# A change to a kernel

A Trainium2 kernel in Tile for eight cores. Each change is traced through the code before it is run; then its result is given, and at the end why.

## The inputs

From the reference program:

~~~python
kernel_name = 'mk_audio_tower_d1_tok_audfeat2048_r4_aa2db9'
~~~

The reference program's inputs, by name, type and shape, before any split over the cores:

~~~text
x: bfloat16 [64, 750, 1]
L0_tok_W: bfloat16 [512, 128]
L0_tok_b: bfloat16 [512]
L0_attn_Wq: bfloat16 [512, 512]
L0_attn_Wk: bfloat16 [512, 512]
L0_attn_Wv: bfloat16 [512, 512]
L0_attn_Wo: bfloat16 [512, 512]
L0_ffn_w_gate_up: bfloat16 [4096, 512]
L0_ffn_w_down: bfloat16 [512, 2048]
~~~

## The kernel

This version passes the check below.

~~~python
import math
import ml_dtypes
import numpy as np
import concourse.bass as bass
from concourse import mybir
from concourse.libnrt import get_dma_mask_from_physical, logical_to_physical_core_id
BF = mybir.dt.bfloat16
F32 = mybir.dt.float32
ACTF = mybir.ActivationFunctionType
ALU = mybir.AluOpType
AX = mybir.AxisListType
ET = mybir.EngineType
NB, NT, D, H, DH = 8, 10, 512, 16, 32
TOK = NB * NT
SR = 104
def input_shard_spec():
    return {
        "x": (("core_a", "core_b", "hbm"), None, None),
        "L0_ffn_w_down": (None, ("core_b", "hbm")),
    }
class Cols:
    def __init__(self):
        self.n, self.parts = 0, []
    def add(self, a):
        full = np.zeros((128, a.shape[1]), np.float32)
        full[: a.shape[0]] = a
        self.parts.append(full)
        s = slice(self.n, self.n + a.shape[1])
        self.n += a.shape[1]
        return s
    def data(self):
        return np.concatenate(self.parts, 1)
def _tables():
    inv = 1.0 / 10000.0 ** (np.arange(0, DH, 2, dtype=np.float64) / DH)
    ang = np.arange(NT, dtype=np.float64)[:, None] * inv[None, :]
    cos = np.concatenate([np.cos(ang), np.cos(ang)], 1).T
    sin = np.concatenate([np.sin(ang), -np.sin(ang)], 1).T
    sc = 1.0 / math.sqrt(DH)
    row_h = np.full(128, -1)
    row_q = np.zeros(128, int)
    for hh in range(2):
        for h in range(4):
            for q in range(NT):
                row_h[hh * 64 + h * NT + q] = hh * 4 + h
                row_q[hh * 64 + h * NT + q] = q
    k = np.arange(NT)
    f, b, s = Cols(), Cols(), Cols()
    C = {}
    C["ropeq"] = f.add(np.tile(np.concatenate([cos, sin], 1) * sc, (4, 1)))
    C["ropek"] = f.add(np.tile(np.concatenate([cos, sin], 1), (4, 1)))
    C["nband"] = b.add(np.where(np.abs(row_q[:SR, None] - k[None, :]) <= 1, 0.0, -1e30))
    C["same"] = b.add(((row_h[:SR, None] == row_h[None, :SR]) & (row_h[:SR, None] >= 0)).astype(float))
    C["tieb"] = s.add(np.tile(-4e-6 * k, NB)[None, :])
    sel = np.zeros((NT, SR))
    for p in range(SR):
        if row_h[p] >= 0:
            sel[row_q[p], p] = 1.0
    C["sel"] = s.add(sel)
    caus = np.where(k[None, :] <= np.arange(NT)[:, None], 0.0, -1e30)
    C["caus"] = s.add(np.tile(caus, (1, NB)))
    bm = np.zeros((TOK, TOK))
    for p in range(TOK):
        bm[p, p // NT * NT : p // NT * NT + NT] = 1.0
    C["bmask"] = b.add(bm)
    return C, f.data(), b.data()[:SR], s.data()[:NT]
def kernel(tc, ins, outs):
    with (
        tc.sbuf_pool(name="sb", bufs=1) as sb,
        tc.psum_pool(name="ps", bufs=1) as ps,
        tc.manual_schedule(engines={ET.PE, ET.Activation, ET.DVE, ET.Pool, ET.SP}),
    ):
        _body(tc, ins, outs, sb, ps)
def _body(tc, ins, outs, sb, ps):
    nc = tc.nc
    G = [list(range(8))]
    QN = 4
    NI = 2048 // QN // 128
    NP = QN - 1
    SH = TOK // 2
    C, fnp, bnp, snp = _tables()
    ftab_d = nc.inline_tensor(fnp, name="ftab")
    stab_d = nc.inline_tensor(snp.astype(ml_dtypes.bfloat16), name="stab")
    btab_d = nc.inline_tensor(bnp.astype(ml_dtypes.bfloat16), name="btab")
    pat = sb.tile([TOK, 128], BF, name="pat")
    xa = ins["x"][:, :, :]
    zeros = sb.tile([128, 512], BF, name="zeros")
    nc.vector.memset(zeros[:], 0.0)
    bcol = sb.tile([128, 4], BF, name="bcol")
    nc.scalar.dma_start(out=bcol[:], in_=ins["L0_tok_b"][:].rearrange("(c p) -> p c", p=128))
    nc.gpsimd.dma_start(out=pat[:], in_=bass.AP(xa.tensor, 0, [[750, NB], [64, NT], [1, 128]]))
    identt = sb.tile([128, 128], BF, name="identt")
    nc.gpsimd.memset(identt[:], 0.0)
    nc.gpsimd.affine_select(
        out=identt[:], in_=identt[:], compare_op=ALU.not_equal, fill=1.0, base=0, pattern=[[-1, 128]], channel_multiplier=1
    )
    ident = identt[:]
    ftab = sb.tile([128, fnp.shape[1]], F32, name="ftab_s")
    nc.gpsimd.dma_start(out=ftab[:], in_=ftab_d[:, :])
    def load_T(name, src):
        rows, cols = src.shape
        t = sb.tile([128, cols // 128, rows], BF, name=name)
        nc.sync.dma_start_transpose(out=t[:], in_=src)
        return t
    def load(name, src):
        t = sb.tile([128, src.shape[0] // 128, src.shape[1]], BF, name=name)
        nc.scalar.dma_start(out=t[:], in_=src.rearrange("(r p) i -> p r i", p=128))
        return t
    wtok = load_T("wtok", ins["L0_tok_W"][:, :])
    wq1n = load("wq1n", ins["L0_attn_Wq"][256:512, :])
    wq = [load_T("wq0", ins["L0_attn_Wq"][0:256, :]), sb.tile([128, 4, 256], BF, name="wq1")]
    wk = [load_T(f"wk{a}", ins["L0_attn_Wk"][a * 256 : a * 256 + 256, :]) for a in range(2)]
    won = sb.tile([128, 4, D], BF, name="won")
    for r in range(2):
        nc.sync.dma_start(
            out=won[:, 2 * r : 2 * r + 2],
            in_=ins["L0_attn_Wo"][256 * r : 256 * r + 256, :].rearrange("(r p) i -> p r i", p=128),
        )
    wv = load_T("wv", ins["L0_attn_Wv"][:, :])
    wgu = ins["L0_ffn_w_gate_up"]
    wg = sb.tile([128, 4, NI * 128], BF, name="wg")
    wu = sb.tile([128, 4, NI * 128], BF, name="wu")
    wdn = sb.tile([128, 4, NI * 128], BF, name="wdn")
    wdr = ins["L0_ffn_w_down"][:, :].rearrange("(r p) i -> p r i", p=128)
    def load_wd(hf):
        nc.sync.dma_start(out=wdn[:, 2 * hf : 2 * hf + 2], in_=wdr[:, 2 * hf : 2 * hf + 2])
    for arm in tc.SwitchCoreId([ET.SP], n=256):
        g0 = arm.logical % QN * (NI * 128)
        load_wd(0)
        load_wd(1)
        nc.sync.dma_start_transpose(out=wg[:], in_=wgu[g0 : g0 + NI * 128, :])
        nc.sync.dma_start_transpose(out=wu[:], in_=wgu[2048 + g0 : 2048 + g0 + NI * 128, :])
    ones = sb.tile([128, 128], BF, name="ones")
    nc.vector.memset(ones[:], 1.0)
    eps = sb.tile([128, 1], F32, name="eps")
    nc.vector.memset(eps[:], 1e-5)
    tiny = sb.tile([1, 2], F32, name="tiny")
    nc.vector.memset(tiny[:], 0.0)
    nc.scalar.preload_act_table_set("natural_log_exp_and_others")
    negd = sb.tile([128, 1], BF, name="negd")
    nc.vector.memset(negd[:], -1.0 / D)
    qb = [sb.tile([128, 2, NB, 4, NT], BF, name=f"qb{a}") for a in range(2)]
    every = sb.tile([SH, 2, 2, 8, 256], BF, name="every")
    for a in range(2):
        nc.gpsimd.memset(qb[a][:], 0.0)
    stab = sb.tile([NT, snp.shape[1]], BF, name="stab_s")
    nc.gpsimd.dma_start(out=stab[:], in_=stab_d[:, :])
    btab = sb.tile([SR, bnp.shape[1]], BF, name="btab_s")
    bmask = btab[0:TOK, C["bmask"]]
    nband = btab[0:SR, C["nband"]]
    tieb = stab[0:1, C["tieb"]]
    xp = sb.tile([128, NP, 4, TOK], BF, name="xp")
    rsp = sb.tile([128, NP, TOK], F32, name="rsp")
    yp = sb.tile([NP * SH, 2, 2, 256], BF, name="yp")
    sel3 = sb.tile([NP * SH, SH], BF, name="sel3")
    nc.gpsimd.tensor_tensor(sel3[:], ident[0 : NP * SH, 0:SH], ident[0 : NP * SH, SH : 2 * SH], ALU.add)
    nc.gpsimd.tensor_tensor(sel3[:], sel3[:], ident[0 : NP * SH, 2 * SH : 3 * SH], ALU.add)
    nc.gpsimd.dma_start(out=btab[:], in_=btab_d[:, :])
    def acc4(name):
        return ps.tile([128, 2, 2, TOK], F32, name=name, tag="mm", bufs=4)
    r0 = ps.tile([TOK, D], F32, name="r0", tag="r", bufs=1)
    def warm(n, cols=320):
        for _ in range(n):
            nc.tensor.matmul(r0[:, 0:cols], lhsT=zeros[:, 0:TOK], rhs=zeros[:, 0:cols], start=True, stop=True)
    wqt = [ps.tile([128, 2, 256], BF, name=f"wqt{i}", tag="mm", bufs=4) for i in range(2)]
    qa, ka = [acc4("q0"), acc4("q1")], [acc4("k0"), acc4("k1")]
    warm(9)
    pt_ps = ps.tile([128, TOK], BF, name="pt_ps", tag="sm", bufs=2)
    nc.tensor.transpose(pt_ps[:], pat[:], ident[0:TOK, 0:TOK])
    warm(1)
    ws = [sb.tile([128, 1], F32, name=f"ws{i}") for i in range(2)]
    wjunk = sb.tile([128, 256], BF, name="wjunk")
    nc.scalar.activation(wjunk[:], wtok[:, 0, 0:256], ACTF.Copy, accum_out=ws[0][:])
    nc.vector.tensor_reduce(out=ws[1][:], in_=wtok[:, 0, 256:512], axis=AX.X, op=ALU.add)
    pT = sb.tile([128, TOK], BF, name="pT")
    nc.scalar.copy(pT[:], pt_ps[:])
    wneg = sb.tile([128, 128], BF, name="wneg")
    nc.vector.scalar_tensor_tensor(
        wneg[:], ws[0][:].broadcast_to([128, 128]), ws[1][:], negd[:].broadcast_to([128, 128]), ALU.add, ALU.mult
    )
    bs_ps = ps.tile([128, 4], F32, name="bs_ps", tag="sm", bufs=2)
    nc.tensor.matmul(bs_ps[:], lhsT=ones[:], rhs=bcol[:], start=True, stop=True)
    bs = sb.tile([128, 1], F32, name="bs")
    nc.vector.tensor_reduce(out=bs[:], in_=bs_ps[:], axis=AX.X, op=ALU.add)
    bcc = sb.tile([128, 4], F32, name="bcc")
    nc.vector.scalar_tensor_tensor(bcc[:], bs[:].broadcast_to([128, 4]), -1.0 / D, bcol[:], ALU.mult, ALU.add)
    def token_T(accs, stop):
        for m in range(4):
            nc.tensor.matmul(
                accs[m // 2][:, m % 2, :],
                lhsT=wtok[:, 0, m * 128 : (m + 1) * 128],
                rhs=pT[:],
                start=(m % 2 == 0),
                stop=False,
                skip_group_check=True,
            )
        for acc in accs:
            nc.tensor.matmul(
                acc[:],
                lhsT=wneg[:],
                rhs=pT[:].unsqueeze(1).broadcast_to([128, 2, TOK]),
                start=False,
                stop=stop,
                skip_group_check=True,
            )
    def rstd(sq, name):
        ss = ps.tile([128, TOK], F32, name=name + "_ss", tag="sm", bufs=2)
        for c in range(4):
            nc.tensor.matmul(ss[:], lhsT=ones[:], rhs=sq[:, c, :], start=(c == 0), stop=(c == 3))
        lv = sb.tile([128, TOK], F32, name=name + "_lv")
        nc.scalar.activation(lv[:], ss[:], ACTF.Ln, scale=1.0 / D, bias=eps[:])
        rs = sb.tile([128, TOK], F32, name=name + "_rs")
        nc.scalar.activation(rs[:], lv[:], ACTF.Exp, scale=-0.5)
        return rs, lv
    hT = [ps.tile([128, 2, TOK], F32, name=f"hT{i}", tag=("h", "sm")[i], bufs=(1, 2)[i]) for i in range(2)]
    token_T(hT, True)
    sq1 = sb.tile([128, 4, TOK], BF, name="sq1")
    xT = sb.tile([128, 4, TOK], BF, name="xT")
    vcopy, scopy = nc.vector.tensor_copy, nc.scalar.copy
    for i in range(2):
        s_ = slice(2 * i, 2 * i + 2)
        nc.vector.tensor_tensor(
            xT[:, s_], hT[i][:], bcc[:, s_].unsqueeze(2).broadcast_to([128, 2, TOK]), ALU.add
        )
    nc.scalar.activation(sq1[:, 0:2], xT[:, 0:2], ACTF.Square)
    nc.vector.tensor_tensor(sq1[:, 2:4], xT[:, 2:4], xT[:, 2:4], ALU.mult)
    for i in range(2):
        for c in range(2):
            for r in range(2):
                n = 2 * i + c
                nc.tensor.transpose(
                    wqt[i][:, c, r * 128 : (r + 1) * 128], wq1n[:, r, n * 128 : (n + 1) * 128], ident
                )
    scopy(wq[1][:, 0:2], wqt[0][:])
    rs1, _ = rstd(sq1, "l1")
    perm = sb.tile([128, 128], BF, name="perm")
    for h in range(2):
        nc.gpsimd.tensor_copy(
            perm[:].rearrange("p (h t d) -> p h t d", t=2, d=16)[:, :, h, :],
            ident.rearrange("p (h t d) -> p h t d", t=2, d=16)[:, :, 1 - h, :],
        )
    def proj(acc, w):
        for m in range(2):
            for c in range(4):
                nc.tensor.matmul(
                    acc[:, 0, m, :], lhsT=w[:, c, m * 128 : m * 128 + 128], rhs=xT[:, c, :], start=(c == 0), stop=(c == 3)
                )
    def rope_tab(eng, tab):
        t = sb.tile([128, 2, NB, NT], F32, name=tab + "_t")
        eng.tensor_tensor(
            t[:],
            ftab[:, C[tab]].rearrange("p (i q) -> p i q", i=2).unsqueeze(2).broadcast_to([128, 2, NB, NT]),
            rs1[:].rearrange("p (b q) -> p b q", b=NB).unsqueeze(1).broadcast_to([128, 2, NB, NT]),
            ALU.mult,
        )
        return t[:].rearrange("p i b q -> p i (b q)").unsqueeze(2).broadcast_to([128, 2, 2, TOK])
    def rope_mul(src, tb, name, eng=nc.vector):
        t = sb.tile([128, 2, 2, TOK], BF, name=name)
        eng.tensor_tensor(t[:], src.unsqueeze(1).broadcast_to([128, 2, 2, TOK]), tb, ALU.mult)
        return t
    def rope_add(acc, t, ps_=slice(0, 128)):
        for i, l_ in enumerate((ident, perm[:])):
            nc.tensor.matmul(acc, lhsT=l_[:, ps_], rhs=t[:, i], start=(i == 0), stop=(i == 1))
    def spread(a, src, copy, gs_):
        for g in gs_:
            gs = slice(32 * g, 32 * g + 32)
            copy(
                qb[a][gs].rearrange("p m b h q -> p (m b) h q")[:, :, g, :],
                src[gs].rearrange("p m (b q) -> p (m b) q", q=NT),
            )
    kT = [sb.tile([128, 2, NB, NT], BF, name=f"kT{a}") for a in range(2)]
    def keys(a, copy):
        copy(kT[a][:].rearrange("p m b q -> p m (b q)"), ka[a][:, 1])
    proj(qa[0], wq[0])
    vcopy(wq[1][:, 2:4], wqt[1][:])
    ropeq = rope_tab(nc.vector, "ropeq")
    ropek = rope_tab(nc.vector, "ropek")
    t0 = rope_mul(qa[0][:, 0], ropeq, "qt0")
    proj(qa[1], wq[1])
    q1s = sb.tile([128, 2, TOK], F32, name="q1s")
    scopy(q1s[:], qa[1][:, 0])
    t1 = rope_mul(q1s[:], ropeq, "qt1", nc.gpsimd)
    proj(ka[0], wk[0])
    proj(ka[1], wk[1])
    rope_add(qa[0][:, 1], t0)
    spread(0, qa[0][:, 1], scopy, range(4))
    t = rope_mul(ka[0][:, 0], ropek, "kt0")
    q1b = ps.tile([128, 2, TOK], F32, name="q1b", tag="h", bufs=1)
    rope_add(ka[0][:, 1], t)
    rope_add(qa[1][0:96, 1], t1, slice(0, 96))
    rope_add(q1b[96:128], t1, slice(96, 128))
    t = rope_mul(ka[1][:, 0], ropek, "kt1")
    keys(0, vcopy)
    spread(1, qa[1][:, 1], scopy, (0, 1, 2))
    spread(1, q1b[:], vcopy, (3,))
    rc1 = sb.tile([TOK, 1], F32, name="rc1")
    nc.scalar.dma_start(out=rc1[:], in_=rs1[0:1, :])
    sel = stab[0:NT, C["sel"]]
    caus = stab[0:NT, C["caus"]]
    bd = sb.tile([128, 4, 128], BF, name="bd")
    bneg = sb.tile([1, 1], F32, name="bneg")
    nc.gpsimd.tensor_scalar(bneg[:], bs[0:1, :], -1.0 / D, None, ALU.mult)
    same = sb.tile([SR, SR], F32, name="same")
    nc.gpsimd.tensor_copy(same[:], btab[0:SR, C["same"]])
    nc.gpsimd.tensor_tensor(
        bd[:],
        ident.unsqueeze(1).broadcast_to([128, 4, 128]),
        bcc[:].unsqueeze(2).broadcast_to([128, 4, 128]),
        ALU.mult,
    )
    scs = [ps.tile([SR, NB, NT], F32, name=f"sc{a}", tag="sm", bufs=2) for a in range(2)]
    for a in range(2):
        nc.tensor.matmul(
            scs[a][:].rearrange("p b k -> p (b k)"), lhsT=sel, rhs=caus, start=True, stop=False, skip_group_check=True
        )
    rope_add(ka[1][:, 1], t)
    keys(1, vcopy)
    def scores(a):
        for m in range(2):
            for b in range(NB):
                nc.tensor.matmul(
                    scs[a][m * 64 : m * 64 + 40, b, :],
                    lhsT=qb[a][:, m, b].rearrange("p h q -> p (h q)"),
                    rhs=kT[a][:, m, b, :],
                    start=False,
                    stop=(m == 1 and b == NB - 1),
                    skip_group_check=True,
                )
    scores(0)
    woc = sb.tile([128, 4, D], BF, name="woc")
    wt = []
    wmp = ps.tile([128, 4], F32, name="wmp", tag="h", bufs=1)
    def wo_turn(c, rs_=range(4)):
        if rs_[0] == 0:
            wt.append(ps.tile([128, D], BF, name=f"wt{c}", tag="mm", bufs=4))
        for r in rs_:
            nc.tensor.transpose(wt[c][:, r * 128 : (r + 1) * 128], won[:, r, c * 128 : (c + 1) * 128], ident)
    wo_turn(0, (0, 1))
    scores(1)
    wo_turn(0, (2, 3))
    wo_turn(1)
    for c in range(4):
        for r in range(4):
            nc.tensor.matmul(
                wmp[:, c : c + 1], lhsT=won[:, r, c * 128 : (c + 1) * 128], rhs=negd[:], start=(r == 0), stop=(r == 3)
            )
    wo_turn(2)
    def bc8(t):
        return t[:].unsqueeze(2).broadcast_to([SR, NB, NT])
    def two(shape, name, dt=F32):
        return [sb.tile(shape, dt, name=f"{name}{a}") for a in range(2)]
    SM, FU = [SR, NB], [SR, NB, NT]
    def softmax_a(src, name, after, edt=F32, mid=None):
        mx, sh, e = two(SM, name + "m"), two(FU, name + "s"), two(FU, name + "e", edt)
        for a in range(2):
            nc.vector.tensor_reduce(out=mx[a][:], in_=src[a][:], axis=AX.X, op=ALU.max)
            if mid and not a:
                mid()
            nc.vector.tensor_tensor(sh[a][:], src[a][:], bc8(mx[a]), ALU.subtract)
            nc.scalar.activation(e[a][:], sh[a][:], ACTF.Exp)
            after(a, sh[a])
        return sh, e
    def softmax_b(e, name, odt, after, mid=None):
        dn, rc, p = two(SM, name + "d"), two(SM, name + "r"), two(FU, name + "p", odt)
        def total(a):
            nc.vector.tensor_reduce(out=dn[a][:], in_=e[a][:], axis=AX.X, op=ALU.add)
        def inverse(a):
            nc.vector.reciprocal(rc[a][:], dn[a][:])
        def scale(a):
            nc.vector.tensor_tensor(p[a][:], e[a][:], bc8(rc[a]), ALU.mult)
            after(a, p[a])
        total(0)
        if mid:
            mid()
        inverse(0)
        total(1)
        scale(0)
        inverse(1)
        scale(1)
        return p
    s2 = two(FU, "s2")
    def band(a, sh):
        nc.gpsimd.tensor_tensor(s2[a][:], sh[:], nband.unsqueeze(1).broadcast_to(FU), ALU.add)
    s1, e1 = softmax_a(scs, "a", band)
    nc.gpsimd.remote_dma_hostgen_rebase()
    v = sb.tile([TOK, D], BF, name="v")
    v_ps = ps.tile([TOK, D], F32, name="v_ps", tag="r", bufs=1)
    def values(cs):
        for c in cs:
            nc.tensor.matmul(v_ps[:], lhsT=xT[:, c, :], rhs=wv[:, c, :], start=(c == 0), stop=(c == 3))
    def col_sum(a, p):
        tsf = tss[a][:].rearrange("p b k -> p (b k)")
        nc.tensor.matmul(tsf, lhsT=same[:], rhs=p[:].rearrange("p b k -> p (b k)"), start=False, stop=True)
        values(((), (1, 2, 3))[a])
    tss = [ps.tile(FU, F32, name=f"ts{a}", tag="sm", bufs=2) for a in range(2)]
    for a in range(2):
        nc.tensor.matmul(
            tss[a][:].rearrange("p b k -> p (b k)"), lhsT=ones[0:1, 0:SR], rhs=tieb, start=True, stop=False
        )
    values((0,))
    p1 = softmax_b(e1, "a", F32, col_sum)
    wo_turn(3)
    wmn = sb.tile([128, 4], F32, name="wmn")
    nc.scalar.copy(wmn[:], wmp[:])
    woneg = sb.tile([128, 4], BF, name="woneg")
    nc.scalar.copy(woneg[:], wmp[:])
    def wo_out(c):
        nc.scalar.activation(woc[:, c, :], wt[c][:], ACTF.Identity, bias=wmn[:, c : c + 1])
    for c in range(3):
        wo_out(c)
    nc.gpsimd.tensor_copy(rsp[0:1, 0, 0:1], p1[0][0:1, 0, 0:1])
    at = [ps.tile([128, 2, TOK], F32, name="at0", tag="mm", bufs=4)]
    h2 = [ps.tile([128, 2, TOK], F32, name=f"h2{i}", tag=("h", "mm")[i], bufs=(1, 4)[i]) for i in range(2)]
    token_T(h2, False)
    for m in range(4):
        nc.tensor.matmul(
            h2[m // 2][:, m % 2, :], lhsT=bd[:, m, :], rhs=ones[:, 0:TOK], start=False, stop=False, skip_group_check=True
        )
    wd = sb.tile([128, NI, D], BF, name="wd")
    wdt = [None, None]
    wdt[0] = ps.tile([128, 2, D], BF, name="wdt0", tag="mm", bufs=4)
    at.append(ps.tile([128, 1, TOK], F32, name="at1", tag="mm", bufs=4))
    wdt[1] = ps.tile([128, 2, D], BF, name="wdt1", tag="r", bufs=1)
    def wd_out(i, t):
        (nc.scalar.copy if i else nc.vector.tensor_copy)(wd[:, 2 * i + t], wdt[i][:, t])
    def wd_turn(i, rs_=range(4)):
        for r in rs_:
            for t in range(2):
                c = 2 * i + t
                nc.tensor.transpose(
                    wdt[i][:, t, r * 128 : (r + 1) * 128], wdn[:, r, c * 128 : (c + 1) * 128], ident
                )
    wd_turn(0, (0, 1))
    mx = two(SM, "hm")
    hot = two(FU, "hot", mybir.dt.uint8)
    def top(a):
        nc.vector.tensor_reduce(out=mx[a][:], in_=tss[a][:], axis=AX.X, op=ALU.max)
    def is_top(a):
        nc.vector.tensor_tensor(hot[a][:], tss[a][:], bc8(mx[a]), ALU.is_ge)
    def keep(a):
        nc.vector.copy_predicated(s2[a][:], hot[a][:], s1[a][:])
    top(0)
    is_top(0)
    top(1)
    keep(0)
    is_top(1)
    _, e2 = softmax_a(s2, "c", lambda a, *_: None, BF, lambda: keep(1))
    nc.scalar.copy(v[:], v_ps[:])
    bmr = sb.tile([TOK, TOK], BF, name="bmr")
    aT = sb.tile([128, 4, TOK], BF, name="aT")
    bm = bmr[:].unsqueeze(1).broadcast_to([TOK, 4, TOK]).rearrange("p h (b q) -> p h b q", b=NB)
    tp = [ps.tile([TOK, SR], BF, name=f"tp{a}", tag="sm", bufs=2) for a in range(2)]
    tps = [sb.tile([TOK, SR], BF, name=f"tps{a}") for a in range(2)]
    def turn(a, p):
        nc.tensor.transpose(tp[a][:], p[:].rearrange("p b k -> p (b k)"), ident[0:SR, 0:SR])
        if a == 0:
            wd_turn(0, (2, 3))
    softmax_b(
        e2, "c", BF, turn, lambda: nc.vector.tensor_scalar(bmr[:], bmask, rc1[:], None, ALU.mult)
    )
    wd_turn(1, (0, 1, 3))
    nc.vector.tensor_copy(tps[0][:], tp[0][:])
    nc.scalar.copy(tps[1][:], tp[1][:])
    wo_out(3)
    at.append(ps.tile([128, 1, TOK], F32, name="at2", tag="sm", bufs=2))
    for m in range(4):
        a, mm, ai = m // 2, m % 2, max(m - 1, 0)
        pb = sb.tile([TOK, 4, NB, NT], BF, name=f"pb{m}")
        src = tps[a][:, mm * 64 : mm * 64 + 40].rearrange("p (h q) -> p h q", h=4)
        nc.vector.tensor_tensor(pb[:], src.unsqueeze(2).broadcast_to([TOK, 4, NB, NT]), bm, ALU.mult)
        for g in range(4):
            h = m * 4 + g
            nc.tensor.matmul(
                at[ai][32 * g : 32 * g + 32, mm if m < 2 else 0, :],
                lhsT=v[:, 32 * h : 32 * h + 32],
                rhs=pb[:, g].rearrange("p b q -> p (b q)"),
                start=True,
                stop=True,
            )
        if m == 1:
            wd_turn(1, (2,))
        if m:
            nc.scalar.copy((aT[:, 0:2], aT[:, 2:3], aT[:, 3:4])[ai], at[ai][:])
    for t in range(2):
        wd_out(0, t)
    for c in range(4):
        for m in range(4):
            nc.tensor.matmul(
                h2[m // 2][:, m % 2, :],
                lhsT=woc[:, c, m * 128 : (m + 1) * 128],
                rhs=aT[:, c, :],
                start=False,
                stop=(m % 2 == 1 and c == 3),
                skip_group_check=True,
            )
    mn = ps.tile([1, TOK], F32, name="mn", tag="sm", bufs=2)
    nc.tensor.matmul(mn[:], lhsT=wneg[:, 0:1], rhs=pT[:], start=True, stop=False)
    for c in range(4):
        nc.tensor.matmul(mn[:], lhsT=woneg[:, c : c + 1], rhs=aT[:, c, :], start=False, stop=(c == 3))
    x2 = sb.tile([128, 4, TOK], BF, name="x2")
    sq2 = sb.tile([128, 4, TOK], BF, name="sq2")
    nc.scalar.copy(x2[:, 0:2], h2[0][:])
    nc.vector.tensor_copy(x2[:, 2:4], h2[1][:])
    nc.scalar.activation(sq2[:, 0:2], h2[0][:], ACTF.Square)
    nc.vector.tensor_tensor(sq2[:, 2:4], x2[:, 2:4], x2[:, 2:4], ALU.mult)
    wd_out(1, 0)
    mrow = sb.tile([1, TOK], F32, name="mrow")
    nc.vector.tensor_scalar(mrow[:], mn[:], bneg[:], -1.0, ALU.add, ALU.mult)
    mean = sb.tile([SH, 2], F32, name="mean")
    for s in range(2):
        nc.sync.dma_start(out=mean[:, s : s + 1], in_=mrow[0:1, s * SH : s * SH + SH])
    def gate_up(w, acc, x, t0, n):
        for t in range(n):
            for c in range(4):
                nc.tensor.matmul(
                    acc[:, t],
                    lhsT=w[:, c, (t0 + t) * 128 : (t0 + t + 1) * 128],
                    rhs=x(c),
                    start=(c == 0),
                    stop=(c == 3),
                )
    def act_in(gp, rs, n, cols, name):
        gs = sb.tile([128, n, cols], F32, name=name + "_gs")
        nc.vector.tensor_tensor(gs[:], gp[:], rs.unsqueeze(1).broadcast_to([128, n, cols]), ALU.mult)
        sg = sb.tile([128, n, cols], F32, name=name + "_sg")
        nc.scalar.activation(sg[:], gs[:], ACTF.Silu)
        return sg
    def act_out(sg, up, n, cols, name):
        hh = sb.tile([128, n, cols], BF, name=name + "_hh")
        nc.vector.tensor_tensor(hh[:], sg[:], up[:], ALU.mult)
        return hh
    with tc.collective(replica_groups=G, shared_outs=[xp[:], rsp[:], yp[:], every[:]], sems=13) as cc:
        s_r, s_l, *s_p = cc.sems
        s_x, s_y, s_g = s_p[:NP], s_p[NP : NP + 4], s_p[NP + 4 :]
        def arms():
            for arm in tc.SwitchCoreId([ET.Pool], n=256):
                src = int(arm) % 128
                def to(lg, arm=arm, src=src):
                    dst = logical_to_physical_core_id(lg, arm.node_id_4)
                    return dst, get_dma_mask_from_physical(src, dst), get_dma_mask_from_physical(dst, src)
                yield arm, arm.logical, to
        sent = {}
        def send(arm, to, out, in_, sem):
            dst, mask, _ = to
            cc.remote_dma(
                out, in_, remote_sem=sem, pid=dst % 8, routing_id=arm.pa.rid, dma_engine_mask=mask, local_sem=s_l
            )
            sent[int(arm)] = sent.get(int(arm), 0) + ones_in(mask)
        def ones_in(m):
            return bin(m).count("1")
        QE = 16
        for arm, lg, to in arms():
            for j in range(NP):
                assert ones_in(to(lg ^ (j + 1))[2]) == QE
                send(arm, to(lg ^ (j + 1)), xp[:, j], x2[:], s_x[j])
        gp = ps.tile([128, NI, TOK], F32, name="gp", tag="mm", bufs=4)
        up = ps.tile([128, NI, TOK], F32, name="up", tag="h", bufs=1)
        gate_up(wg, gp, lambda c: x2[:, c, :], 0, 2)
        rs2, lv2 = rstd(sq2, "l2")
        std2 = sb.tile([128, TOK], F32, name="std2")
        nc.scalar.activation(std2[:], lv2[:], ACTF.Exp, scale=0.5)
        rc2 = sb.tile([SH, 2], F32, name="rc2")
        for s in range(2):
            nc.sync.dma_start(out=rc2[:, s : s + 1], in_=rs2[0:1, s * SH : s * SH + SH])
        nc.scalar.preload_act_table_set("silu_and_others")
        gate_up(wg, gp[:, 2:4], lambda c: x2[:, c, :], 2, 2)
        gate_up(wu, up, lambda c: x2[:, c, :], 0, NI)
        for arm, lg, to in arms():
            for j in range(NP):
                send(arm, to(lg ^ (j + 1)), rsp[:, j], rs2[:], s_r)
        x2s = sb.tile([128, 4, TOK], F32, name="x2s")
        nc.gpsimd.tensor_tensor(x2s[:], x2[:], std2[:].unsqueeze(1).broadcast_to([128, 4, TOK]), ALU.mult)
        cc.wait_inc(s_r, NP * QE, acquire=[rsp[:]])
        sg = act_in(gp, rs2[:], NI, TOK, "own")
        wd_out(1, 1)
        PC = NP * TOK
        gq = [ps.tile([128, 2, PC], F32, name=f"gq{i}", tag="mm", bufs=4) for i in range(NI // 2)]
        for j in range(NP):
            cc.wait_inc(s_x[j], QE, acquire=[xp[:, j]])
            for i, js in (((0, (0,)), (1, (0,))), (), ((0, (1, 2)), (1, (1, 2))))[j]:
                for jj in js:
                    gate_up(wg, gq[i][:, :, jj * TOK : (jj + 1) * TOK], lambda c: xp[:, jj, c, :], 2 * i, 2)
        gs = [sb.tile([128, NI, NP, SH], F32, name=f"gs{s}") for s in range(2)]
        sgq = [sb.tile([128, NI, NP, SH], F32, name=f"sgq{s}") for s in range(2)]
        hq = [[sb.tile([128, 2, NP * SH], BF, name=f"hq{s}{i}") for i in range(2)] for s in range(2)]
        uq = [ps.tile([128, NI, NP * SH], F32, name=f"uq{s}", tag="mm", bufs=4) for s in range(2)]
        def gate_in(i, s):
            ts = slice(s * SH, s * SH + SH)
            nc.vector.tensor_tensor(
                gs[s][:, 2 * i : 2 * i + 2],
                gq[i][:].rearrange("p t (j s q) -> p t j s q", j=NP, s=2)[:, :, :, s],
                rsp[:, :, ts].unsqueeze(1).broadcast_to([128, 2, NP, SH]),
                ALU.mult,
            )
        for s in range(2):
            ts = slice(s * SH, s * SH + SH)
            for i in range(NI // 2):
                gate_in(i, s)
            nc.scalar.activation(sgq[s][:], gs[s][:], ACTF.Silu)
            gate_up(wu, uq[s], lambda c: xp[:, :, c, ts], 0, NI)
        for s in range(2):
            for i in range(NI // 2):
                ts = slice(2 * i, 2 * i + 2)
                nc.vector.tensor_tensor(
                    hq[s][i][:], sgq[s][:, ts].rearrange("p t j q -> p t (j q)"), uq[s][:, ts], ALU.mult
                )
            if s == 0:
                hh = act_out(sg, up, NI, TOK, "own")
        of = outs[0][:, :, :].rearrange("b n d -> (b n) d").rearrange("(r p) d -> p r d", r=8)
        pieces = [(s, f) for f in range(2) for s in range(2)]
        z = sb.tile([128, 4, TOK], BF, name="z")
        def own_start(f):
            return ps.tile([128, 2, TOK], F32, name=f"po{f}", tag="mm", bufs=4)
        def own(f, po, c):
            cs = slice((2 * f + c) * 128, (2 * f + c + 1) * 128)
            for t in range(NI):
                nc.tensor.matmul(
                    po[:, c, :], lhsT=wd[:, t, cs], rhs=hh[:, t, :], start=(t == 0), stop=(t == NI - 1)
                )
        def residual(f, po):
            fs = slice(2 * f, 2 * f + 2)
            nc.vector.tensor_tensor(z[:, fs], po[:], x2s[:, fs], ALU.add)
        ys = sb.tile([NP * SH, 2, 2, 256], BF, name="ys")
        pp = [ps.tile([NP * SH, 256], F32, name=f"pp{i}", tag="mm", bufs=4) for i in range(4)]
        def down(i, t):
            s, f = pieces[i]
            nc.tensor.matmul(
                pp[i][:],
                lhsT=hq[s][t // 2][:, t % 2],
                rhs=wd[:, t, f * 256 : f * 256 + 256],
                start=(t == 0),
                stop=(t == NI - 1),
            )
        def ready(i, copy):
            s, f = pieces[i]
            copy(ys[:, s, f], pp[i][:])
        po0 = own_start(0)
        for i, copy in enumerate((scopy, scopy, scopy, scopy)):
            for t in range(NI):
                down(i, t)
            ready(i, copy)
            if i == 0:
                for c in range(2):
                    own(0, po0, c)
                residual(0, po0)
        for arm, lg, to in arms():
            for i, (s, f) in enumerate(pieces):
                for j in range(NP):
                    js = slice(j * SH, j * SH + SH)
                    send(arm, to(lg ^ (j + 1)), yp[js, s, f], ys[js, s, f], s_y[i])
        po1 = own_start(1)
        sm = [
            [
                ps.tile([SH, 128], F32, name=f"sm{i}{k}", tag=tag, bufs={"r": 1, "h": 1, "sm": 2, "mm": 4}[tag])
                for k, tag in enumerate((("r", "h"), ("sm", "mm"), ("sm", "mm"))[i])
            ]
            for i in range(3)
        ]
        def own_rows(i):
            s, f = pieces[i]
            for c in range(2):
                nc.tensor.matmul(
                    sm[i][c][:], lhsT=z[:, 2 * f + c, s * SH : s * SH + SH], rhs=ident,
                    start=True, stop=False, skip_group_check=True,
                )
        def finish(i):
            s, f = pieces[i]
            cc.wait_inc(s_y[i], NP * QE, acquire=[yp[:, s, f]])
            rc, mean_ = rc2[:, s : s + 1], mean[:, s : s + 1]
            for k, t in enumerate(sm[i]):
                nc.tensor.matmul(
                    t[:], lhsT=sel3[:], rhs=yp[:, s, f, k * 128 : k * 128 + 128], start=False, stop=True, skip_group_check=True
                )
            for k, t in enumerate(sm[i]):
                o_ = every[:, s, f, 0, k * 128 : k * 128 + 128]
                if k:
                    nc.scalar.activation(o_, t[:], ACTF.Identity, scale=rc, bias=mean_)
                else:
                    nc.vector.tensor_scalar(o_, t[:], rc, mean_, ALU.mult, ALU.add)
        own_rows(0)
        finish(0)
        for c in range(2):
            own(1, po1, c)
        residual(1, po1)
        sm.append([ps.tile([SH, 128], F32, name=f"sm3{k}", tag="rh"[k], bufs=1) for k in range(2)])
        for i in range(1, 4):
            own_rows(i)
            finish(i)
        for arm, lg, to in arms():
            r = lg % 8
            for i, (s, f) in enumerate(pieces):
                if r:
                    send(arm, to(lg - r), every[:, s, f, r, :], every[:, s, f, 0, :], s_g[i])
                else:
                    cc.wait_inc(
                        s_g[i], sum(ones_in(to(lg + q)[2]) for q in range(1, 8)), acquire=[every[:, s, f]]
                    )
            cc.wait_inc(s_l, sent[int(arm)], block_collective=True)
        for arm in tc.SwitchCoreId([ET.SP], n=256):
            if arm.logical % 8 == 0:
                for s, f in pieces:
                    nc.sync.dma_start(
                        out=of[s * SH : s * SH + SH, :, f * 256 : f * 256 + 256], in_=every[:, s, f]
                    )
~~~

## The check

Each version is built for the chip and then run in the instruction-level simulator with its race detector on. The run must end, and the outputs must be finite and agree with the reference within bounds. A version can fail by a data race, a semaphore race, a deadlock, NaN or inf, wrong values, a read of memory that it has not written, or a refusal by the build. The simulator fills memory that was never written with NaN and refuses most reads of bytes that still belong to an earlier tile. Tile gives a tile its slot at its first write; tiles of one tag take their slots in the order in which the code first writes them, while other ready work may be reordered; a deadlock over slots is found when the kernel is built.

## Change 1, to the kernel above

~~~diff
--- before.py
+++ after.py
@@ -48,7 +48,6 @@
     C = {}
     C["ropeq"] = f.add(np.tile(np.concatenate([cos, sin], 1) * sc, (4, 1)))
     C["ropek"] = f.add(np.tile(np.concatenate([cos, sin], 1), (4, 1)))
-    C["nband"] = b.add(np.where(np.abs(row_q[:SR, None] - k[None, :]) <= 1, 0.0, -1e30))
     C["same"] = b.add(((row_h[:SR, None] == row_h[None, :SR]) & (row_h[:SR, None] >= 0)).astype(float))
     C["tieb"] = s.add(np.tile(-4e-6 * k, NB)[None, :])
     sel = np.zeros((NT, SR))
@@ -58,6 +57,10 @@
     C["sel"] = s.add(sel)
     caus = np.where(k[None, :] <= np.arange(NT)[:, None], 0.0, -1e30)
     C["caus"] = s.add(np.tile(caus, (1, NB)))
+    near = np.abs(np.arange(NT)[:, None] - k[None, :]) <= 1
+    C["apart"] = s.add(
+        np.concatenate([np.tile(np.where(near == w, caus, -1e30), (1, NB)) for w in (True, False)], 1)
+    )
     bm = np.zeros((TOK, TOK))
     for p in range(TOK):
         bm[p, p // NT * NT : p // NT * NT + NT] = 1.0
@@ -146,7 +149,6 @@
     nc.gpsimd.dma_start(out=stab[:], in_=stab_d[:, :])
     btab = sb.tile([SR, bnp.shape[1]], BF, name="btab_s")
     bmask = btab[0:TOK, C["bmask"]]
-    nband = btab[0:SR, C["nband"]]
     tieb = stab[0:1, C["tieb"]]
     xp = sb.tile([128, NP, 4, TOK], BF, name="xp")
     rsp = sb.tile([128, NP, TOK], F32, name="rsp")
@@ -312,6 +314,18 @@
         nc.tensor.matmul(
             scs[a][:].rearrange("p b k -> p (b k)"), lhsT=sel, rhs=caus, start=True, stop=False, skip_group_check=True
         )
+    apart = [ps.tile([SR, 2, NB, NT], F32, name=f"xn{a}", tag="mm", bufs=4) for a in range(2)]
+    for a in range(2):
+        nc.tensor.matmul(
+            apart[a][:].rearrange("p t b k -> p (t b k)"),
+            lhsT=sel,
+            rhs=stab[0:NT, C["apart"]],
+            start=True,
+            stop=False,
+            skip_group_check=True,
+        )
+    nident = sb.tile([128, 128], BF, name="nident")
+    nc.gpsimd.tensor_scalar(nident[:], ident, -1.0, None, ALU.mult)
     rope_add(ka[1][:, 1], t)
     keys(1, vcopy)
     def scores(a):
@@ -325,7 +339,19 @@
                     stop=(m == 1 and b == NB - 1),
                     skip_group_check=True,
                 )
+    def scores_apart(a):
+        for m in range(2):
+            for b in range(NB):
+                nc.tensor.matmul(
+                    apart[a][m * 64 : m * 64 + 40, :, b, :],
+                    lhsT=qb[a][:, m, b].rearrange("p h q -> p (h q)"),
+                    rhs=kT[a][:, m, b, :].unsqueeze(1).broadcast_to([128, 2, NT]),
+                    start=False,
+                    stop=(m == 1 and b == NB - 1),
+                    skip_group_check=True,
+                )
     scores(0)
+    scores_apart(0)
     woc = sb.tile([128, 4, D], BF, name="woc")
     wt = []
     wmp = ps.tile([128, 4], F32, name="wmp", tag="h", bufs=1)
@@ -334,53 +360,59 @@
             wt.append(ps.tile([128, D], BF, name=f"wt{c}", tag="mm", bufs=4))
         for r in rs_:
             nc.tensor.transpose(wt[c][:, r * 128 : (r + 1) * 128], won[:, r, c * 128 : (c + 1) * 128], ident)
-    wo_turn(0, (0, 1))
     scores(1)
-    wo_turn(0, (2, 3))
+    scores_apart(1)
+    wo_turn(0)
     wo_turn(1)
     for c in range(4):
         for r in range(4):
             nc.tensor.matmul(
                 wmp[:, c : c + 1], lhsT=won[:, r, c * 128 : (c + 1) * 128], rhs=negd[:], start=(r == 0), stop=(r == 3)
             )
-    wo_turn(2)
     def bc8(t):
         return t[:].unsqueeze(2).broadcast_to([SR, NB, NT])
     def two(shape, name, dt=F32):
         return [sb.tile(shape, dt, name=f"{name}{a}") for a in range(2)]
     SM, FU = [SR, NB], [SR, NB, NT]
-    def softmax_a(src, name, after, edt=F32, mid=None):
-        mx, sh, e = two(SM, name + "m"), two(FU, name + "s"), two(FU, name + "e", edt)
-        for a in range(2):
-            nc.vector.tensor_reduce(out=mx[a][:], in_=src[a][:], axis=AX.X, op=ALU.max)
-            if mid and not a:
-                mid()
-            nc.vector.tensor_tensor(sh[a][:], src[a][:], bc8(mx[a]), ALU.subtract)
-            nc.scalar.activation(e[a][:], sh[a][:], ACTF.Exp)
-            after(a, sh[a])
-        return sh, e
-    def softmax_b(e, name, odt, after, mid=None):
-        dn, rc, p = two(SM, name + "d"), two(SM, name + "r"), two(FU, name + "p", odt)
-        def total(a):
-            nc.vector.tensor_reduce(out=dn[a][:], in_=e[a][:], axis=AX.X, op=ALU.add)
-        def inverse(a):
-            nc.vector.reciprocal(rc[a][:], dn[a][:])
-        def scale(a):
-            nc.vector.tensor_tensor(p[a][:], e[a][:], bc8(rc[a]), ALU.mult)
-            after(a, p[a])
-        total(0)
-        if mid:
-            mid()
-        inverse(0)
-        total(1)
-        scale(0)
-        inverse(1)
-        scale(1)
-        return p
-    s2 = two(FU, "s2")
-    def band(a, sh):
-        nc.gpsimd.tensor_tensor(s2[a][:], sh[:], nband.unsqueeze(1).broadcast_to(FU), ALU.add)
-    s1, e1 = softmax_a(scs, "a", band)
+    def top_of(src, name):
+        t = sb.tile(SM, F32, name=name)
+        nc.vector.tensor_reduce(out=t[:], in_=src, axis=AX.X, op=ALU.max)
+        return t
+    def total_of(src, name):
+        t = sb.tile(SM, F32, name=name)
+        nc.vector.tensor_reduce(out=t[:], in_=src, axis=AX.X, op=ALU.add)
+        return t
+    def inverse_of(src, name):
+        t = sb.tile(SM, F32, name=name)
+        nc.vector.reciprocal(t[:], src[:])
+        return t
+    e1, m1, m2, x2d = two(FU, "e1"), [None, None], [None, None], [None, None]
+    eb, ez = two(FU, "eb"), two(FU, "ez")
+    def less_top(a):
+        s = sb.tile(FU, F32, name=f"as{a}")
+        nc.vector.tensor_tensor(s[:], scs[a][:], bc8(m1[a]), ALU.subtract)
+        nc.scalar.activation(e1[a][:], s[:], ACTF.Exp)
+    def apart_less_top(a):
+        x2d[a] = sb.tile([SR, 2, NB, NT], F32, name=f"xs{a}")
+        nc.vector.tensor_tensor(
+            x2d[a][:],
+            apart[a][:],
+            m2[a][:].unsqueeze(1).unsqueeze(3).broadcast_to([SR, 2, NB, NT]),
+            ALU.subtract,
+        )
+        nc.scalar.activation(eb[a][:], x2d[a][:, 0], ACTF.Exp)
+        nc.scalar.activation(ez[a][:], x2d[a][:, 1], ACTF.Exp, scale=-1.0)
+    m1[0] = top_of(scs[0][:], "m10")
+    less_top(0)
+    m1[1] = top_of(scs[1][:], "m11")
+    m2[0] = top_of(apart[0][:, 0], "m20")
+    less_top(1)
+    apart_less_top(0)
+    d1, r1 = [None, None], [None, None]
+    d1[0] = total_of(e1[0][:], "d10")
+    m2[1] = top_of(apart[1][:, 0], "m21")
+    d1[1] = total_of(e1[1][:], "d11")
+    r1[0] = inverse_of(d1[0], "r10")
     nc.gpsimd.remote_dma_hostgen_rebase()
     v = sb.tile([TOK, D], BF, name="v")
     v_ps = ps.tile([TOK, D], F32, name="v_ps", tag="r", bufs=1)
@@ -397,7 +429,27 @@
             tss[a][:].rearrange("p b k -> p (b k)"), lhsT=ones[0:1, 0:SR], rhs=tieb, start=True, stop=False
         )
     values((0,))
-    p1 = softmax_b(e1, "a", F32, col_sum)
+    p1 = two(FU, "p1")
+    def scale(a):
+        nc.vector.tensor_tensor(p1[a][:], e1[a][:], bc8(r1[a]), ALU.mult)
+        col_sum(a, p1[a])
+    r1[1] = inverse_of(d1[1], "r11")
+    scale(0)
+    scale(1)
+    apart_less_top(1)
+    wh, ebn = two(FU, "wh"), two(FU, "ebn")
+    bmr = sb.tile([TOK, TOK], BF, name="bmr")
+    def join(a, eng):
+        d2 = total_of(eb[a][:], f"d2{a}")
+        w = sb.tile(FU, F32, name=f"w{a}")
+        eng.scalar_tensor_tensor(w[:], ez[a][:], 1e30, bc8(d2), ALU.min, ALU.mult)
+        lw = sb.tile(FU, F32, name=f"lw{a}")
+        nc.scalar.activation(lw[:], w[:], ACTF.Ln, bias=1.0)
+        nc.scalar.activation(wh[a][:], lw[:], ACTF.Exp, scale=-1.0)
+        r2 = inverse_of(d2, f"r2{a}")
+        return lambda: nc.gpsimd.tensor_tensor(ebn[a][:], eb[a][:], bc8(r2), ALU.mult)
+    norm0 = join(0, nc.vector)
+    wo_turn(2)
     wo_turn(3)
     wmn = sb.tile([128, 4], F32, name="wmn")
     nc.scalar.copy(wmn[:], wmp[:])
@@ -430,33 +482,38 @@
                     wdt[i][:, t, r * 128 : (r + 1) * 128], wdn[:, r, c * 128 : (c + 1) * 128], ident
                 )
     wd_turn(0, (0, 1))
-    mx = two(SM, "hm")
-    hot = two(FU, "hot", mybir.dt.uint8)
-    def top(a):
-        nc.vector.tensor_reduce(out=mx[a][:], in_=tss[a][:], axis=AX.X, op=ALU.max)
+    hot, hw, hwb = two(FU, "hot"), two(FU, "hw"), two(FU, "hwb", BF)
     def is_top(a):
-        nc.vector.tensor_tensor(hot[a][:], tss[a][:], bc8(mx[a]), ALU.is_ge)
-    def keep(a):
-        nc.vector.copy_predicated(s2[a][:], hot[a][:], s1[a][:])
-    top(0)
+        mx = top_of(tss[a][:], f"hm{a}")
+        nc.vector.tensor_tensor(hot[a][:], tss[a][:], bc8(mx), ALU.is_ge)
     is_top(0)
-    top(1)
-    keep(0)
+    norm1 = join(1, nc.vector)
+    norm0()
+    norm1()
     is_top(1)
-    _, e2 = softmax_a(s2, "c", lambda a, *_: None, BF, lambda: keep(1))
     nc.scalar.copy(v[:], v_ps[:])
-    bmr = sb.tile([TOK, TOK], BF, name="bmr")
     aT = sb.tile([128, 4, TOK], BF, name="aT")
     bm = bmr[:].unsqueeze(1).broadcast_to([TOK, 4, TOK]).rearrange("p h (b q) -> p h b q", b=NB)
-    tp = [ps.tile([TOK, SR], BF, name=f"tp{a}", tag="sm", bufs=2) for a in range(2)]
+    tp = [ps.tile([TOK, SR], F32, name=f"tp{a}", tag="sm", bufs=2) for a in range(2)]
     tps = [sb.tile([TOK, SR], BF, name=f"tps{a}") for a in range(2)]
     def turn(a, p):
-        nc.tensor.transpose(tp[a][:], p[:].rearrange("p b k -> p (b k)"), ident[0:SR, 0:SR])
+        for i, (l_, r_) in enumerate(((hwb[a], ident), (p, nident[:]))):
+            nc.tensor.matmul(
+                tp[a][:], lhsT=l_[:].rearrange("p b k -> p (b k)"), rhs=r_[0:SR, 0:SR], start=(i == 0), stop=(i == 1)
+            )
         if a == 0:
             wd_turn(0, (2, 3))
-    softmax_b(
-        e2, "c", BF, turn, lambda: nc.vector.tensor_scalar(bmr[:], bmask, rc1[:], None, ALU.mult)
-    )
+    bh = [None, None]
+    for a in range(2):
+        nc.vector.tensor_tensor(hw[a][:], hot[a][:], wh[a][:], ALU.mult)
+        nc.scalar.copy(hwb[a][:], hw[a][:])
+    for a in range(2):
+        bh[a] = top_of(hw[a][:], f"bh{a}")
+    nc.vector.tensor_scalar(bmr[:], bmask, rc1[:], None, ALU.mult)
+    for a in range(2):
+        p = sb.tile(FU, BF, name=f"p2{a}")
+        nc.vector.scalar_tensor_tensor(p[:], bc8(bh[a]), -1.0, ebn[a][:], ALU.add, ALU.mult)
+        turn(a, p)
     wd_turn(1, (0, 1, 3))
     nc.vector.tensor_copy(tps[0][:], tp[0][:])
     nc.scalar.copy(tps[1][:], tp[1][:])
~~~

### Trace

1. Hunks in order.
- Tables: column `nband` leaves `btab`; `apart` (10 rows, 160 columns) joins `stab`.
- The `nband` slice goes.
- New PSUM tiles `xn0`, `xn1` `[SR, 2, NB, NT]` F32 on tag `mm`; new SBUF `nident` made on Pool.
- `scores_apart` writes `apart[a]`; `wo_turn(0)` is joined into one call, `wo_turn(2)` moves down.
- `softmax_a`, `softmax_b` and `band` go; new `e1`, `eb`, `ez`, `x2d`, `m1`, `m2`.
- `join` makes `w`, `lw`, `wh`, `r2`, `ebn`; `bmr` is declared earlier.
- `hot` becomes F32; `copy_predicated` goes; `hw`, `hwb`, `bh` arrive.
- `tp` becomes F32, written by two matmuls per head half instead of one transpose.

2. Table shapes. `np.tile(..., (1, NB))` gives `[10, 80]`, and the two joined give `[10, 160]`, matching the `(t b k)` flattening. Column half 0 holds `caus` where |q-k| <= 1, else -1e30; half 1 holds `caus` where the key is far, else -1e30. `stab` sizes itself from `snp`, and `btab` from `bnp`. The names agree.

3. PSUM size and operands. `apart` takes 160 * 4 = 640 bytes, inside one 2 KiB bank. The `start=True` matmul covers all 104 rows, hence all four quadrants. Each later write is partitions 0:40 or 64:104, `[40, 2, 10]`, against a moving `[128, 2, 10]` broadcast. For m=0,b=0, a middle m=0,b=4 and the last m=1,b=7, the columns are b*10 and 80+b*10, always within 160. Rows 40:64 keep the zeros that `sel` gives them, so they are written.

4. Do the `mm` slots deadlock? First writes: wqt0, wqt1, q0, q1 fill four slots; k0, k1 follow the wqt tiles. `xn0` and `xn1` follow q0 and q1, whose last readers are `spread(0, qa[0][:, 1], ...)` and `spread(1, qa[1][:, 1], ...)`, both written earlier. `wt0`, `wt1` follow k0, k1, released by `keys(0, vcopy)` and `keys(1, vcopy)`. `wt2` follows `xn0`, last read by the subtract in `apart_less_top(0)`; `wt3` follows `xn1`, read by `apart_less_top(1)`. Both DVE subtracts come before the moved `wo_turn(2)` and `wo_turn(3)`.

5. Can the DVE stall ahead of those subtracts on PE work queued behind `wo_turn(2)`? Its preceding instructions read `scs`, `apart`, `e1` and `r1`, all produced before that point. `col_sum` runs ahead of `wo_turn(2)` on PE too. No cycle forms. Afterwards h2[1], wdt0, at0, at1 follow wt0 to wt3, released by `wo_out(0)` to `wo_out(3)`, each emitted before the write that needs it.

6. Tag `sm`: scs0, scs1, tss0, tss1, tp0, tp1. The `tss` tiles need the subtracts in `less_top`; the `tp` tiles need `is_top(0)` and `is_top(1)`, emitted earlier. Tag `h`: wmp is still read by `wmn` and `woneg` before h2[0].

7. Removed ordering: `keep` had overwritten `s2` after `band`. Both are gone with their tile. `rsp` still gets its early write from `p1[0]`, which exists as a list. `rc1` is loaded far above the `bmr` multiply. `eb`, `ez`, `wh`, `ebn` each have a writer before their reader, and `norm0` captures its own `r2`.

8. Engine legality. Pool reads `eb`, `r2` and `ident`, all SBUF. The DVE instructions take at most one PSUM tensor. `tp` is `hwb.T` plus `p.T` times minus identity, bf16 operands into F32, with start on the first and stop on the second. Output is `[80, 104]`, 416 bytes. `wd_turn` between halves writes another bank.

9. Is the algebra the same? A far causal hot key should weigh e^x / (d2 + e^x), x being its score less `m2`. `wh` = exp(-ln(1 + e^-x * d2)) is exactly that. The others become (1 - bh) * eb / d2, supplied as (bh - 1) * ebn times -1. A near hot key gets wh near 0 and keeps its banded share. The old select-then-softmax result is reproduced.

10. What is `ez` at masked entries? Take row 0 (q=0, k=0, near). `apart[0][0, 1, b, 0]` is about -1e30 plus a small score. Every real row has its diagonal in half 0, so `m2` is an ordinary score, and `x2d[:, 1]` is about -1e30 at its masked entries. Then `nc.scalar.activation(ez[a][:], x2d[a][:, 1], ACTF.Exp, scale=-1.0)` evaluates exp(+1e30). That overflows fp32. The Trainium skill's ScalarE page states exp overflows far positive and maps +Inf to +Inf.

11. How many entries? For q=5, keys 4, 5, 6 are near and 7, 8, 9 are non-causal, so six of ten are masked in half 1. Every real row in both halves a=0 and a=1 writes inf into `ez`.

12. Does a line close it? `eng.scalar_tensor_tensor(w[:], ez[a][:], 1e30, bc8(d2), ALU.min, ALU.mult)` caps the value afterwards: w is at most about 3e30, ln about 70, `wh` about 1e-31. So no inf reaches the output. The cap comes one instruction after the inf has been stored in SBUF, however. In the earlier kernel every masked exponential was exp(-1e30) = 0, so no inf was ever stored.

13. `Ln` now takes arguments near 1e30; the Trainium skill gives no input bound for it. At masked places its result only needs to be large.

14. Weighing: slots, ordering, shapes and algebra all close. The one remaining fault is certain to arise on every schedule: `ez` holds inf by construction. The output would stay finite thanks to the `min`, so the doubt is whether an inf on the way is refused; the printed lines do not show that. The forecast is a failure by inf first met at the `ez` activation, with a clear chance of a pass if only outputs are examined.

Verdict before the run: it produces NaN or inf (chance of passing: 42 in 100).

### Result

The version produced NaN or inf.

~~~text
concourse.bass_interp.WorkerFailure: Worker process crashed during simulation: 1 (exit code 1), 2 (exit code 1), 3 (exit code 1), 4 (exit code 1), 5 (exit code 1), 6 (exit code 1), 7 (exit code 1), 8 (exit code 1)
Worker 1 raised bass_rust.NonfiniteError: dt.float32@xs0_1450_set+80:[[160, 104], [1, 80]]_acted has 4096 nonfinite elements, 49.23076923076923%
(The other workers' errors are in this exception's `raised`, and on stderr.)
~~~

## Trying a fix

Steps 10 to 12 found it: `+80` of `xs0` is half 1, and 8 heads times 8 batches times 64 masked query-key pairs gives 4096 of 8320. The exponent must be bounded before `Exp`, since `min` comes too late; a clamp on `x2d` also covers very low real scores.

~~~diff
--- before.py
+++ after.py
@@ -402,4 +402,5 @@
         )
         nc.scalar.activation(eb[a][:], x2d[a][:, 0], ACTF.Exp)
+        nc.vector.tensor_scalar(x2d[a][:, 1], x2d[a][:, 1], -60.0, None, ALU.max)
         nc.scalar.activation(ez[a][:], x2d[a][:, 1], ACTF.Exp, scale=-1.0)
     m1[0] = top_of(scs[0][:], "m10")
~~~

With the input at least -60, `ez` is at most about 1e26, `w` a few times that, and `wh` at masked keys is about e^-60, so their weight stays negligible. The in-place clamp reads and writes the same SBUF elements and takes no new space or PSUM slot. What remains is a fault the early stop hid, such as a race or a value error further on; ordering and algebra appear closed. Chance of passing: 84 in 100.

The patched version stopped with an error in the simulator.

~~~text
concourse.bass_interp.WorkerFailure: Worker process crashed during simulation: 1 (exit code 1), 2 (exit code 1), 3 (exit code 1), 4 (exit code 1), 5 (exit code 1), 6 (exit code 1), 7 (exit code 1), 8 (exit code 1)
Worker 1 raised AssertionError: Valid range for Ln on the Scalar Engine is [-1.8446744073709552e19, 1.8446744073709552e19], got 1.1419945e26
(The other workers' errors are in this exception's `raised`, and on stderr.)
~~~

### A second try, on top of the first

The first fault is gone: no nonfinite `ez` is reported. The patch fell short on the next step, a limit that the inf had hidden. The message gives `Ln` on the Scalar Engine a range up to 1.8446744073709552e19 and reports 1.1419945e26, which is exp(60): a masked entry clamped to -60, with a `d2` near 1, reaches `nc.scalar.activation(lw[:], w[:], ACTF.Ln, bias=1.0)`. The cap 1e30 in `join` lies above that limit too. The limit is about e^44.4. In real rows `d2` sums at most three terms of at most 1, so the exponent must stay below about 43.2. Rows 40 to 63 hold zeros, giving `ez` 1 and `d2` 10. A clamp at -40 bounds `w` by 3 times 2.4e17, about 7.1e17. It is best placed at the same line, which keeps both `Exp` and `Ln` in range.

~~~diff
--- before.py
+++ after.py
@@ -402,5 +402,5 @@
         )
         nc.scalar.activation(eb[a][:], x2d[a][:, 0], ACTF.Exp)
-        nc.vector.tensor_scalar(x2d[a][:, 1], x2d[a][:, 1], -60.0, None, ALU.max)
+        nc.vector.tensor_scalar(x2d[a][:, 1], x2d[a][:, 1], -40.0, None, ALU.max)
         nc.scalar.activation(ez[a][:], x2d[a][:, 1], ACTF.Exp, scale=-1.0)
     m1[0] = top_of(scs[0][:], "m10")
~~~

`w` plus 1 is now at most about 7.1e17, some 26 times below the stated limit. Masked keys get `wh` of at least about 1e-18, far below bf16 resolution beside weights near 1, so the output should not move. No instruction, tile or slot is added. The remaining risk is a fault after `Ln` that neither run reached, such as a race or a wrong value in the joined weights. Chance of passing: 86 in 100.

The patched version passed the check.

The run confirms that -40 keeps both activations in range for these inputs; the patched version was not run on a chip. It cures the fault, at the price of one in-place DVE instruction per half. Real far scores below -40 now weigh as if at -40. `ALU.min` with 1e30 no longer binds and could go. "must stay below about 43.2" is false: causal near keys are only q-1 and q, so `d2` is at most 2 on real rows and the limit is about 43.7.

## Why change 1 failed

Two rules decide the case, and both come from the messages: a non-finite activation result ends the run, even where a later instruction would cap it, and an argument of `Ln` outside its stated range ends it too. The cap of 1e30 in `join` serves neither: it acts after the store and lies above the second limit, so the change would have failed at `Ln` even with the inf allowed.

Before the change, each of these softmax exponents was a value less the maximum of its own ten keys, so at most 0, and no `Exp` there could overflow, and no `Ln` took a softmax value.

The Trainium skill's ScalarE page says that exp overflows far positive. On a chip nothing printed shows harm from the stored inf, so for that first fault only the checker is seen to object.

The trace in hindsight. The forecast was right, and steps 10 to 12 decided it.

Step 12 has a false number. "`wh` about 1e-31" is false: with `d2` between 1 and 2 and the cap at 1e30, it is about 5e-31 to 1e-30. Its "one instruction after" is also wrong: the `min` is the first reader of `ez`, but many instructions stand between the two in the code.

The result settles step 14's doubt: an inf on the way is refused. Step 14's "The one remaining fault" is false, as the first try showed. Step 13 had looked at the right place: its "only needs to be large" is false, because the argument must also stay within the range of `Ln`. The patched version passed with the change's slots, ordering and algebra otherwise untouched.

To carry over. When a rewrite applies Exp with a negative scale to scores masked by -1e30, evaluate the masked entries at that instruction: a `min` placed after the Exp comes too late for a checker that tests each activation's result. Then carry the bound on to every later activation, such as a `Ln`, and choose it for the narrowest range among them.
